# A change to a kernel

A Trainium2 kernel in raw Bass. Each change is traced through the code before it is run; then its result is given, and at the end why.

## The inputs

From the reference program:

~~~python
kernel_name = 'mk_adaln_d2_jaxref_r8_4ce3cd'
~~~

The reference program's inputs, by name, type and shape:

~~~text
L0_attn_x: float32 [1, 2048, 256]
L0_attn_slope_rate: float32 [16, 1, 1]
L0_attn_W_qkvu: float32 [1024, 256]
L0_attn_W_out: float32 [256, 256]
L0_ffn_w_gate_router: float32 [8, 256]
L0_ffn_w_gate_proj: float32 [8, 96, 256]
L0_ffn_w_up_proj: float32 [8, 96, 256]
L0_ffn_w_down_proj: float32 [8, 256, 96]
L0_c: float32 [1, 256]
L0_wmod: float32 [256, 1536]
L1_attn_W_K: float32 [16, 128, 256]
L1_attn_W_Q: float32 [16, 128, 256]
L1_attn_W_V: float32 [16, 128, 256]
L1_attn_W_O: float32 [256, 2048]
L1_ffn_gate_w: float32 [8, 256]
L1_ffn_base_gate_up: float32 [256, 1408]
L1_ffn_base_down: float32 [704, 256]
L1_ffn_expert_gate_up: float32 [8, 256, 1408]
L1_ffn_expert_down: float32 [8, 704, 256]
L1_c: float32 [1, 256]
L1_wmod: float32 [256, 1536]
~~~

## The kernel

This version passes the check below. Parts that the changes do not touch are left out, as marked.

~~~python
from contextlib import ExitStack
import concourse.bass as bass
from concourse import mybir
F32 = mybir.dt.float32
F32R = mybir.dt.float32r
I32 = mybir.dt.int32
ALU = mybir.AluOpType
ACT = mybir.ActivationFunctionType
AX = mybir.AxisListType
P = 128
LN_EPS = 1e-5
RMS_EPS = 1e-6
LEAST_GATE = 0.25
MASKED = -1e10
LOWEST = -3.0e38
class Turn:
    def __init__(self):
        self.fixed, self.round = 0, None
    def at(self):
        return self.fixed if self.round is None else self.fixed + self.round
    def next(self):
        at = self.at()
        self.fixed += 1
        return at
    def enter(self, i, per):
        self.round, self.start, self.per = i * per, self.fixed, per
    def leave(self, rounds):
        assert self.fixed == self.start + self.per, (self.fixed, self.start, self.per)
        self.fixed, self.round = self.start + self.per * rounds, None
def wait(eng, sem, value):
    if isinstance(value, int) and value <= 0:
        return
    eng.wait_ge(sem, value)
def two_blocks(nc, x_in, slope, w_qk, w_kvu, w_out0, router0, gu0, down0, c0, wmod0,
               w_k, w_q, w_v, w_o, router1, gu1, down1, c1, wmod1, out, stop=9):
    S, D = x_in.shape
    NT = S // P
    KB = D // P
    CH = 512
    NC_ = S // CH
    TC = CH // P
    H0 = slope.shape[0]
    D0 = D // H0
    STRIP = 32
    HG = P // STRIP
    G0 = H0 // HG
    H1, _, DH = w_k.shape
    E = router0.shape[1]
    ctx = ExitStack()
    with ctx:
        def sem(name):
            return ctx.enter_context(nc.semaphore(name))
        def sb(name, shape, dt=F32, where=ctx):
            return where.enter_context(nc.sbuf_tensor(name, shape, dt))
        bank = [ctx.enter_context(nc.psum_tensor(f"bank{n}", [P, 512], F32)) for n in range(8)]
        WORK, SIDE = 4, 4
# ... lines 57 to 72 left out
        def norm_buffers(where, tag):
            return (sb(f"xhat{tag}", [P, 2 * TC, D], where=where), sb(f"hf{tag}", [P, 4, CH], where=where))
# ... lines 75 to 125 left out
        F_L = [down0.shape[1], down1.shape[1]]
        FT = -(-F_L[1] // P)
        FMAX = F_L[1]
# ... lines 129 to 134 left out
        HID = 8
# ... lines 136 to 158 left out
        SLOT = 4
        def row_width(q, r):
            return (q * TC + r + 1) * P
        def row_start(q, r):
            return sum(row_width(NC_ - 2 + q % 2, a) + SLOT for a in range(r))
        prob = [sb(f"prob{n}", [P, row_start(n, TC)], where=st) for n in range(2)]
        PTR = 4
# ... lines 166 to 179 left out
        nmax = sb("nmax", [P, NC_, TC], where=st)
# ... lines 181 to 198 left out
        n_lo = [sem(f"n_lo{n}") for n in range(4)]
# ... lines 200 to 231 left out
        s_full = sem("s_full")
        s_free = sem("s_free")
        s_hi = sem("s_hi")
        s_row = sem("s_row")
        s_exp = sem("s_exp")
# ... lines 237 to 239 left out
        s_z = sem("s_z")
# ... lines 241 to 245 left out
        def mo(n):
            return ((xhat, hf), (xhat_m, hf_m), (xhat_s, hf_s), (xhat_m, hf_m))[n]
        XD = [1 + NT * a for a in (1, gu0.shape[0], H1, gu1.shape[0])]
        A_EXPS = H0 + G0 + 2
        A_BASE = 2 * 2 + NC_ * KB
        A_WORK = 2 * G0 + 6 * TC
        S_RING = 3
        HEAD_WORK = 2 * NC_ + TC * sum(range(1, NC_ + 1)) + NT // 2
        PAIR_WORK = NT // 2 + 2 * HEAD_WORK
        PAIR_SPLIT, PAIR_LOADS = 10, 7 * 16
        HEAD_PT = sum(TC * (q + 1) for q in range(NC_))
        Z_BANK = 7
        ORDER = [("K", 0, 0), ("Q", 0, 0), ("Q", 0, 1), ("V", 0, 0), ("S", 0, 0), ("Q", 0, 2), ("S", 0, 1),
                 ("Q", 0, 3), ("T", 0, 0), ("S", 0, 2), ("O", 0, 0), ("T", 0, 1), ("S", 0, 3), ("O", 0, 1),
                 ("T", 0, 2), ("K", 1, 0), ("Q", 1, 0), ("Q", 1, 1), ("O", 0, 2), ("T", 0, 3),
                 ("S", 1, 0), ("Q", 1, 2), ("O", 0, 3), ("S", 1, 1), ("Q", 1, 3),
                 ("T", 1, 0), ("S", 1, 2), ("O", 1, 0), ("T", 1, 1), ("S", 1, 3), ("O", 1, 1),
                 ("T", 1, 2), ("O", 1, 2), ("T", 1, 3), ("O", 1, 3)]
        ROWS_BY = {}
        for what, j, q in ORDER:
            if what == "S":
                ROWS_BY[j, q] = TC * (len(ROWS_BY) + 1)
        def work_of(what, q):
            return {"K": NC_, "Q": 1, "V": NT // 2, "S": TC * (q + 1), "T": 0, "O": TC // 2}[what]
        def work_behind(n):
            return sum(work_of(what, q) for what, _, q in ORDER[:n])
        assert work_behind(len(ORDER)) == PAIR_WORK and PAIR_WORK % S_RING == 0 and 2 * HEAD_PT % 4 == 0
        m_tiles = [[(f * P, min(P, F - f * P)) for f in range(-(-F // P))] for F in F_L]
        m_count = [gu0.shape[0], gu1.shape[0]]
        m_base = [A_BASE + NC_ * A_WORK + NC_ * KB]
        m_base.append(m_base[0] + m_count[0] * 2 * len(m_tiles[0]) * NC_ + 2 * NC_ * KB)
        @block.sync
        def _(sp):
            sp.dma_start(cin[:, :], c0).then_inc(c_loaded, 16)
            sp.dma_start(wmod[:, :, :], wmod0.rearrange("(k p) n -> p k n", p=P)).then_inc(wmod_loaded, 16)
            for c in range(NC_):
                sp.dma_start(x[:, c * TC:(c + 1) * TC, :],
                             x_in[c * CH:(c + 1) * CH, :].rearrange("(t p) d -> p t d", p=P)).then_inc(x_loaded[c], 16)
            sp.dma_start(nslope[:, :], slope.rearrange("h a b -> (a b) h").to_broadcast([P, H0])).then_inc(a_loaded[3], 16)
            with nc.allow_non_contiguous_dma(reason="one slope for each strip"):
                for r in range(HG):
                    sp.dma_start(nslope_s[r * STRIP:(r + 1) * STRIP, :],
                                 slope[r::HG].rearrange("h a b -> (a b) h").to_broadcast([STRIP, G0])).then_inc(a_loaded[4], 16)
            sp.dma_start(wqk[:, :, :], w_qk.rearrange("(k p) n -> p k n", p=P)).then_inc(a_loaded[0], 16)
            sp.dma_start(wkvu[:, :, :], w_kvu.rearrange("(k p) n -> p k n", p=P)).then_inc(a_loaded[1], 16)
            sp.dma_start(wo0[:, :, :], w_out0.rearrange("(k p) n -> p k n", p=P)).then_inc(a_loaded[2], 16)
            sp.wait_ge(mod_step, 5)
            sp.dma_start(cin[:, :], c1).then_inc(c_loaded, 16)
            sp.dma_start(wmod[:, :, :], wmod1.rearrange("(k p) n -> p k n", p=P)).then_inc(wmod_loaded, 16)
            def load_expert(n, e, before, before_dn):
                gu, dn, F = (gu0, gu1)[n], (down0, down1)[n], F_L[n]
                wait(sp, m_raw[n], before)
                sp.dma_start(mgu[:, :, 0:2 * F], gu[bass.ds(e, 1), :, :].rearrange("a (k p) f -> p (a k) f", p=P)).then_inc(m_gu[n], 16)
                wait(sp, m_raw[n], before_dn)
                full = F // P
                if full:
                    sp.dma_start(mdn[:, 0:full, :], dn[bass.ds(e, 1), 0:full * P, :].rearrange("a (f p) d -> p (a f) d", p=P)).then_inc(m_dn[n], 16)
                sp.dma_start(mdn[0:F - full * P, full, :], dn[bass.ds(e, 1), full * P:F, :].rearrange("a p d -> (a p) d")).then_inc(m_dn[n], 16)
            def mixture(n):
                router = (router0, router1)[n]
                sp.wait_ge(x_done[2 * n], XD[2 * n])
                sp.dma_start(rt[:, :, :], router.rearrange("(k p) e -> p k e", p=P)).then_inc(m_rt[n], 16)
                sp.wait_ge(n_lo[2 * n + 1], NC_ * KB)
                load_expert(n, 0, 0, 0)
                rounds = (m_count[n] - 1) // 2
                with sp.Fori(0, rounds) as i:
                    for half in range(2):
                        load_expert(n, 2 * i + half + 1, i * 10 + 5 * half + 2, i * 10 + 5 * half + 5)
                if m_count[n] - 2 * rounds == 2:
                    load_expert(n, m_count[n] - 1, 10 * rounds + 2, 10 * rounds + 5)
            if stop >= 1:
                mixture(0)
            if stop >= 2:
                sp.wait_ge(x_done[1], XD[1])
                def load_pair(i):
                    for j in range(2):
                        for a, w in enumerate((w_k, w_q)):
                            sp.dma_start(wkq[:, :, (2 * j + a) * DH:(2 * j + a + 1) * DH],
                                         w[bass.ds(2 * i + j, 1), :, :].rearrange("a (k p) h -> p (a k) h", p=P)).then_inc(s_w, 16)
                        sp.dma_start(wv[:, :, j * DH:(j + 1) * DH],
                                     w_v[bass.ds(2 * i + j, 1), :, :].rearrange("a (k p) h -> p (a k) h", p=P)).then_inc(s_w, 16)
                    sp.dma_start(wo[:, :, :], w_o[bass.ds(2 * i, 2), :, :].rearrange("a p d -> p a d")).then_inc(s_w, 16)
                load_pair(0)
                with sp.Fori(0, H1 // 2 - 1) as i:
                    sp.wait_ge(s_split, i * PAIR_SPLIT + PAIR_SPLIT)
                    load_pair(i + 1)
            if stop >= 3:
                mixture(1)
            last = min(stop, 3)
            sp.wait_ge(x_done[last], XD[last])
            for c in range(NC_):
                sp.dma_start(out[c * CH:(c + 1) * CH, :].rearrange("(t p) d -> p t d", p=P),
                             x[:, c * TC:(c + 1) * TC, :]).then_inc(stored, 16)
            sp.wait_ge(stored, 16 * NC_)
        @block.gpsimd
        def _(pool):
            def rounded(out_, in_):
                ones_ = one[:, :].rearrange("p (a b) -> p a b", a=1).to_broadcast(list(in_.shape))
                return pool.tensor_tensor(out_, in_, ones_, ALU.mult)
# ... lines 345 to 391 left out
            with pool.Fori(0, NC_) as i:
                pool.wait_ge(n_lo[0], KB * i + KB)
                pool.wait_ge(work_full, A_BASE + i * A_WORK)
                for k in range(KB):
# ... lines 396 to 414 left out
            def mixture(n):
# ... lines 416 to 430 left out
                T = m_count[n]
# ... lines 432 to 444 left out
            if stop >= 2:
                pool.wait_ge(x_done[1], XD[1])
                pool.memset(negmask[:, :], 0.0).then_inc(s_neg, 1)
                pool.wait_ge(s_neg, 1)
                pool.affine_select(out=negmask[:, :], in_=negmask[:, :], compare_op=ALU.is_ge, fill=MASKED,
                                   base=0, pattern=[[-1, P]], channel_multiplier=1).then_inc(s_neg, 1)
                after = {(what, j, q): work_behind(n + 1) for n, (what, j, q) in enumerate(ORDER)}
                def split_pair(pair, used):
                    at = pair * PAIR_SPLIT
                    pool.wait_ge(s_w, pair * PAIR_LOADS + PAIR_LOADS)
                    def split(hi, lo, raw, step):
                        rounded(hi, raw).then_inc(s_split, 1)
                        pool.wait_ge(s_split, at + step + 1)
                        pool.tensor_tensor(lo, raw, hi.bitcast(F32), ALU.subtract).then_inc(s_split, 1)
                    used(after["V", 0, 0])
                    split(wv_hi[:, :, :], wv_lo[:, :, :], wv[:, :, :], 0)
                    for j in range(2):
                        used(after["Q", j, NC_ - 1])
                        c = slice(2 * j * DH, (2 * j + 2) * DH)
                        split(wkq_hi[:, :, c], wkq_lo[:, :, c], wkq[:, :, c], 2 + 2 * j)
                    for j in range(2):
                        pool.tensor_tensor(wo[:, j, :], wo[:, j, :], gates[1][:, 0, :], ALU.mult).then_inc(s_split, 1)
                    pool.wait_ge(s_split, at + 8)
                    used(PAIR_WORK)
                    split(wo_hi[:, :, :], wo_lo[:, :, :], wo[:, :, :], 8)
                split_pair(0, lambda work: None)
                with pool.Fori(0, H1 // 2 - 1) as i:
                    split_pair(i + 1, lambda work: pool.wait_ge(s_full, i * PAIR_WORK + work))
            if stop >= 3:
                mixture(1)
        @block.vector
        def _(dve):
            work = Turn()
            for n in range(2):
# ... lines 479 to 494 left out
                dve.tensor_scalar(gsgn[:, :, :], g, 0.0, 2.0, ALU.is_ge, ALU.mult).then_inc(mod_step, 1)
                dve.scalar_tensor_tensor(gabs[:, :, :], g, -1.0, g, ALU.mult, ALU.max).then_inc(mod_step, 1)
                dve.wait_ge(mod_step, 5 * n + 3)
                dve.tensor_scalar(gabs[:, :, :], gabs[:, :, :], LEAST_GATE, None, ALU.max).then_inc(mod_step, 1)
                dve.wait_ge(mod_step, 5 * n + 4)
                dve.scalar_tensor_tensor(g, gsgn[:, :, :], -1.0, gabs[:, :, :], ALU.add, ALU.mult).then_inc(mod_step, 1)
            def norm(n):
                xh, hfb = mo(n)
                layer, v = n // 2, 2 * (n % 2)
                if n:
                    dve.wait_ge(x_done[n - 1], XD[n - 1])
                for t in range(NT):
                    if n == 0 and t % TC == 0:
                        dve.wait_ge(x_loaded[t // TC], 16)
                    dve.bn_stats(stats[:, t, :], x[:, t, :]).then_inc(n_step[n], 1)
                dve.wait_ge(n_step[n], NT)
                dve.tensor_tensor(msum[:, :], stats[:, :, 1], stats[:, :, 4], ALU.add).then_inc(n_step[n], 1)
                dve.tensor_tensor(mdif[:, :], stats[:, :, 1], stats[:, :, 4], ALU.subtract).then_inc(n_step[n], 1)
                dve.tensor_tensor(vsum[:, :], stats[:, :, 2], stats[:, :, 5], ALU.add).then_inc(n_step[n], 1)
                dve.wait_ge(n_step[n], NT + 3)
                dve.tensor_tensor(mdif[:, :], mdif[:, :], mdif[:, :], ALU.mult).then_inc(n_step[n], 1)
                dve.tensor_scalar(msum[:, :], msum[:, :], 0.5, None, ALU.mult).then_inc(n_step[n], 1)
                dve.wait_ge(n_step[n], NT + 4)
                dve.scalar_tensor_tensor(vsum[:, :], mdif[:, :], D / 4, vsum[:, :], ALU.mult, ALU.add).then_inc(n_step[n], 1)
                dve.wait_ge(n_std[n], 1)
                dve.reciprocal(rstd[:, :], rstd[:, :]).then_inc(n_step[n], 1)
                dve.wait_ge(n_step[n], NT + 7)
                first = work.at()
                lo_of = lambda u: (h_lo[:, u % KB, u // KB * CH:(u // KB + 1) * CH], h_hi[:, u % KB, u // KB * CH:(u // KB + 1) * CH])
                def lo_part(u):
                    lo, hi = lo_of(u)
                    dve.wait_ge(n_hi[n], u + 1)
                    dve.tensor_tensor(lo, hfb[:, u % 4, :], hi.bitcast(F32), ALU.subtract).then_inc(n_lo[n], 1)
                def turned(c):
                    for k in range(KB):
                        u, at = c * KB + k, work.next()
                        dve.wait_ge(work_full, at + 1)
                        dve.tensor_scalar(hfb[:, u % 4, :], bank[at % WORK][:, :], cols[layer][:, v + 1, k:k + 1],
                                          cols[layer][:, v, k:k + 1], ALU.mult, ALU.add).then_inc(work_free, 1)
                        if u >= 1:
                            lo_part(u - 1)
                for c in range(NC_):
                    if c >= 2:
                        dve.wait_ge(work_full, first + KB * (c - 1))
                    for t in range(c * TC, (c + 1) * TC):
                        dve.tensor_scalar(xh[:, t % (2 * TC), :], x[:, t, :], msum[:, t:t + 1], rstd[:, t:t + 1],
                                          ALU.subtract, ALU.mult).then_inc(n_xhat[n], 1)
                    if c >= 1:
                        turned(c - 1)
                turned(NC_ - 1)
                lo_part(NC_ * KB - 1)
            def tables():
                dve.wait_ge(consts, 8)
                dve.tensor_copy(lag[:, :], lag_i[:, :]).then_inc(a_tab, 1)
                dve.tensor_copy(rowf[:, :], rowi[:, :]).then_inc(a_tab, 1)
                dve.tensor_copy(endf[:, :], endi[:, :]).then_inc(a_tab, 1)
                dve.wait_ge(a_loaded[3], 16)
                dve.tensor_scalar(nslope[:, :], nslope[:, :], -1.0, None, ALU.mult).then_inc(a_tab, 1)
                dve.wait_ge(a_loaded[4], 16 * HG)
                dve.tensor_scalar(nslope_s[:, :], nslope_s[:, :], -1.0, None, ALU.mult).then_inc(a_tab, 1)
                dve.wait_ge(a_tab, 5)
                dve.tensor_scalar(lag[:, :], lag[:, :], 0.0, None, ALU.max).then_inc(a_tab, 1)
            def linear_attention():
                dve.wait_ge(a_exp, A_EXPS)
# ... lines 559 to 569 left out
                    def by_token(t):
                        at = work.next()
                        dve.wait_ge(a_ks, token(t) + 1)
                        dve.tensor_tensor(kd[:, t % 2, :, 0:D0], ksil[:, t % 2, :].rearrange("p (h d) -> p h d", d=D0),
                                          kdec[:, :].rearrange("p (h a) -> p h a", a=1).to_broadcast([P, H0, D0]), ALU.mult).then_inc(a_kd, 1)
                        dve.tensor_copy(vt[:, t % 2, :], bank[(work.fixed - 1) % WORK][:, D:2 * D]).then_inc(work_free, 1)
                        work.next()
                        dve.wait_ge(work_full, at + 2)
                        dve.tensor_copy(ut[:, t % 2, :], bank[(work.fixed - 1) % WORK][:, 0:D]).then_inc(work_free, 1)
                    def out_lo(t):
                        at = work.next()
                        dve.wait_ge(a_ohi, token(t) + 1)
                        dve.tensor_tensor(oT_lo[:, t, :], bank[(work.fixed - 1) % WORK][:, 0:D], oT_hi[:, t, :].bitcast(F32),
                                          ALU.subtract).then_inc(work_free, 1)
# ... lines 584 to 621 left out
            def mixture(n):
# ... lines 623 to 625 left out
                def done(ins):
                    step[0] += 1
                    ins.then_inc(m_top[n], 1)
                    dve.wait_ge(m_top[n], step[0])
                done(dve.tensor_copy(rt_hi[:, :, :], rt[:, :, :]))
                done(dve.tensor_tensor(rt_lo[:, :, :], rt[:, :, :], rt_hi[:, :, :].bitcast(F32), ALU.subtract))
# ... lines 632 to 656 left out
                        def lo_part():
                            u = lo.next()
                            w = tiles[f_of[0]][1]
                            f_of[0] += 1
                            dve.wait_ge(m_hi[n], u + 1)
                            s = (lo.fixed - 1) % HID
                            dve.tensor_tensor(hid_lo[0:w, s, :], hid[0:w, (lo.fixed - 1) % 2, :], hid_hi[0:w, s, :].bitcast(F32),
                                              ALU.subtract).then_inc(m_lo[n], 1)
# ... lines 665 to 701 left out
            def softmax_attention():
# ... lines 703 to 706 left out
                exps = Turn()
                dve.memset(rinv[:, :, :], 0.0).then_inc(s_free, S_RING)
                dve.memset(spare[:, :], 0.0).then_inc(x_done[2], 1)
                dve.wait_ge(s_neg, 2)
                def projected(lo, hi, scale=None):
                    u, b = work_s.next(), bank[(work_s.fixed - 1) % S_RING]
                    dve.wait_ge(s_hi, his.next() + 1)
                    src = b[:, :]
                    if len(lo.shape) == 3:
                        src = src.rearrange("p (t h) -> p t h", t=2)
                    if scale is None:
                        dve.tensor_tensor(lo, src, hi.bitcast(F32), ALU.subtract).then_inc(s_free, 1)
                    else:
                        dve.scalar_tensor_tensor(lo, src, scale, hi.bitcast(F32), ALU.mult, ALU.subtract).then_inc(s_free, 1)
                def keys(j, q):
                    for c in range(NC_):
                        projected(KT_lo[:, c * CH:(c + 1) * CH], KT_hi[:, c * CH:(c + 1) * CH])
                def queries(j, q):
                    projected(QT_lo[:, q % 2, :], QT_hi[:, q % 2, :], DH ** -0.5)
                def values(j, q):
                    for t in range(0, NT, 2):
                        projected(V_lo[:, t:t + 2, :], V_hi[:, t:t + 2, :])
                def scores(j, q):
                    p = prob[q % 2]
                    for r in range(TC):
                        at0, width = row_start(q, r), row_width(q, r)
                        for c in range(q + 1):
                            u, b = work_s.next(), bank[(work_s.fixed - 1) % S_RING]
                            dve.wait_ge(s_full, u + 1)
                            n = CH if c < q else r * P
                            if n:
                                ins = dve.tensor_scalar(p[:, at0 + c * CH:at0 + c * CH + n], b[:, 0:n], 1.0, LOWEST, ALU.mult, ALU.max,
                                                        accum_out=p[:, at0 + width + c:at0 + width + c + 1])
                            if c < q:
                                ins.then_inc(s_free, 1)
                            else:
                                dve.tensor_tensor(p[:, at0 + width - P:at0 + width], b[:, n:n + P], negmask[:, :], ALU.add).then_inc(s_free, 1)
                        dve.wait_ge(s_free, u + 1 + S_RING)
                        rows.next()
                        dve.tensor_reduce(nmax[:, q, r:r + 1], p[:, at0 + width - P:at0 + width + q + (r > 0)], AX.X, ALU.max,
                                          negate=True).then_inc(s_row, 1)
                def turned(j, q):
                    for kt in range(TC * (q + 1)):
                        r0 = max(0, kt - TC * q) * P
                        u = pt.next()
                        s = (pt.fixed - 1) % 4
                        dve.wait_ge(s_phi, u + 1)
                        dve.tensor_tensor(pT_lo[:, s, r0:CH], bank[S_RING + s][:, r0:CH], pT_hi[:, s, r0:CH].bitcast(F32),
                                          ALU.subtract).then_inc(s_plo, 1)
                    dve.wait_ge(s_zhi, z.next() + 1)
                    dve.tensor_tensor(zT_lo[:, :], bank[Z_BANK][:, :], zT_hi[:, :].bitcast(F32), ALU.subtract).then_inc(s_zlo, 1)
                def outputs(j, q):
                    e = exps.next()
                    dve.wait_ge(s_exp, ROWS_BY[j, q] + rounds_rows())
                    dve.reciprocal(rinv[:, q, :], rsum[:, q, :]).then_inc(s_inv, 1)
                    dve.wait_ge(s_inv, e + 1)
                    dve.wait_ge(x_done[2], added.at() + 1)
                    for t in range(TC):
                        if t % 2 == 0:
                            u = work_s.next()
                            dve.wait_ge(s_full, u + 1)
                            b = bank[(work_s.fixed - 1) % S_RING]
                        k = q * TC + t
                        ins = dve.scalar_tensor_tensor(x[:, k, :], b[:, t % 2 * D:(t % 2 + 1) * D], rinv[:, q, t:t + 1], x[:, k, :],
                                                       ALU.mult, ALU.add)
                        added.next()
                        ins.then_inc(x_done[2], 1)
                        if t % 2:
                            dve.wait_ge(x_done[2], added.at() + 1)
                            dve.memset(spare[:, :], 0.0).then_inc(s_free, 1)
                steps = {"K": keys, "Q": queries, "V": values, "S": scores, "T": turned, "O": outputs}
                with dve.Fori(0, H1 // 2) as i:
                    rounds_rows = lambda: i * (2 * NT)
                    work_s.enter(i, PAIR_WORK)
                    for turn, per in ((pt, 2 * HEAD_PT), (added, 2 * NT), (rows, 2 * NT), (z, 2 * NC_),
                                      (his, NT // 2 + 4 * NC_), (exps, 2 * NC_)):
                        turn.enter(i, per)
                    for what, j, q in ORDER:
                        steps[what](j, q)
                for turn in (work_s, pt, added, rows, z, his, exps):
                    turn.leave(H1 // 2)
            tables()
# ... lines 789 to 800 left out
        def _(act):
# ... lines 802 to 808 left out
            def norm(n):
                _, hfb = mo(n)
                act.wait_ge(n_step[n], NT + 6)
                act.activation(rstd[:, :], vsum[:, :], ACT.Sqrt, scale=1.0 / D, bias=eps_ln[:, :]).then_inc(n_std[n], 1)
                for u in range(NC_ * KB):
                    at = work.next()
                    act.wait_ge(work_free, at + 1)
                    act.activation(h_hi[:, u % KB, u // KB * CH:(u // KB + 1) * CH], hfb[:, u % 4, :], ACT.Copy).then_inc(n_hi[n], 1)
            def tables():
                act.wait_ge(a_tab, 6)
                for g in range(G0):
                    for r in range(HG):
                        h = g * HG + r
                        act.activation(decay[:, r, g, :], lag[:, :], ACT.Exp, scale=nslope[:, h:h + 1]).then_inc(a_exp, 1)
                for g in range(G0):
                    act.activation(qdec[:, g, :], rowf[:, :], ACT.Exp, scale=nslope_s[:, g:g + 1]).then_inc(a_exp, 1)
                act.activation(kdec[:, :], nslope[:, :], ACT.Exp, scale=endf[:, :]).then_inc(a_exp, 1)
                act.activation(bdec[:, :], nslope_s[:, :], ACT.Exp, scale=float(P)).then_inc(a_exp, 1)
# ... lines 827 to 835 left out
                    def by_token(t):
                        at = work.next()
                        act.wait_ge(work_full, at + 1)
                        act.activation(ksil[:, t % 2, :], bank[(work.fixed - 1) % WORK][:, 0:D], ACT.Silu).then_inc(a_ks, 1)
                        work.next()
                    def out_hi(t):
                        at = work.next()
                        act.wait_ge(work_full, at + 1)
                        act.activation(oT_hi[:, t, :], bank[(work.fixed - 1) % WORK][:, 0:D], ACT.Copy).then_inc(a_ohi, 1)
# ... lines 845 to 868 left out
                        def hi_part(f, at):
                            w = tiles[f][1]
                            hi.next()
                            act.wait_ge(work_free, at + 2)
                            act.activation(hid_hi[0:w, (hi.fixed - 1) % HID, :], hid[0:w, (hi.fixed - 1) % 2, :],
                                           ACT.Copy).then_inc(m_hi[n], 1)
# ... lines 875 to 897 left out
            def softmax_attention():
                work_s, pt, z, rows = Turn(), Turn(), Turn(), Turn()
                def projected(hi, scale=1.0):
                    u, b = work_s.next(), bank[(work_s.fixed - 1) % S_RING]
                    src = b[:, :]
                    if len(hi.shape) == 3:
                        src = src.rearrange("p (t h) -> p t h", t=2)
                    act.wait_ge(s_full, u + 1)
                    act.activation(hi, src, ACT.Copy, scale=scale).then_inc(s_hi, 1)
                def keys(j, q):
                    for c in range(NC_):
                        projected(KT_hi[:, c * CH:(c + 1) * CH])
                def queries(j, q):
                    projected(QT_hi[:, q % 2, :], DH ** -0.5)
                def values(j, q):
                    for t in range(0, NT, 2):
                        projected(V_hi[:, t:t + 2, :])
                def scores(j, q):
                    for r in range(TC):
                        at0, width = row_start(q, r), row_width(q, r)
                        work_s.fixed += q + 1
                        act.wait_ge(s_row, rows.next() + 1)
                        act.activation(prob[q % 2][:, at0:at0 + width], prob[q % 2][:, at0:at0 + width], ACT.Exp,
                                       bias=nmax[:, q, r:r + 1], accum_out=rsum[:, q, r:r + 1]).then_inc(s_exp, 1)
                def turned(j, q):
                    for kt in range(TC * (q + 1)):
                        r0 = max(0, kt - TC * q) * P
                        u = pt.next()
                        s = (pt.fixed - 1) % 4
                        act.wait_ge(s_pt, u + 1)
                        act.activation(pT_hi[:, s, r0:CH], bank[S_RING + s][:, r0:CH], ACT.Copy).then_inc(s_phi, 1)
                    act.wait_ge(s_z, z.next() + 1)
                    act.activation(zT_hi[:, :], bank[Z_BANK][:, :], ACT.Copy).then_inc(s_zhi, 1)
                def outputs(j, q):
                    work_s.fixed += TC // 2
                steps = {"K": keys, "Q": queries, "V": values, "S": scores, "T": turned, "O": outputs}
                with act.Fori(0, H1 // 2) as i:
                    for turn, per in ((work_s, PAIR_WORK), (pt, 2 * HEAD_PT), (z, 2 * NC_), (rows, 2 * NT)):
                        turn.enter(i, per)
                    for what, j, q in ORDER:
                        steps[what](j, q)
                for turn in (work_s, pt, z, rows):
                    turn.leave(H1 // 2)
            tables()
# ... lines 942 to 953 left out
        def _(pe):
            work = Turn()
            def work_bank():
                at = work.next()
                wait(pe, work_free, at + 1 - WORK)
                return bank[(work.fixed - 1) % WORK]
            def three(dst, lhs, rhs, first, last):
                for a, b in ((0, 0), (0, 1), (1, 0)):
                    ins = pe.matmul(dst, lhs[a], rhs[b], start=first and (a, b) == (0, 0),
                                    stop=last and (a, b) == (1, 0), skip_group_check=True)
                return ins
# ... lines 965 to 982 left out
            def norm(n):
                xh, _ = mo(n)
                for c in range(NC_):
                    pe.wait_ge(n_xhat[n], (c + 1) * TC)
                    for k in range(KB):
                        b = work_bank()
                        for t in range(TC):
                            ins = pe.transpose(b[:, t * P:(t + 1) * P], xh[:, (c * TC + t) % (2 * TC), k * P:(k + 1) * P], ident[:, :])
                        ins.then_inc(work_full, 1)
# ... lines 992 to 1007 left out
                    def by_token(t):
                        for c0_, c1_ in ((0, 2 * D), (2 * D, 3 * D)):
                            b = work_bank()
                            for k in range(KB):
                                ins = three(b[:, 0:c1_ - c0_], [h[:, k, t * P:(t + 1) * P] for h in hc],
                                            [w[:, k, c0_:c1_] for w in (wkvu_hi, wkvu_lo)], k == 0, k == KB - 1)
                            ins.then_inc(work_full, 1)
                        return work.at()
                    def turn_out(t, gated):
                        b = work_bank()
                        pe.wait_ge(work_free, gated + 1)
                        for k in range(KB):
                            ins = pe.transpose(b[:, k * P:(k + 1) * P], ou[:, t % 2, k * P:(k + 1) * P], ident[:, :])
                        ins.then_inc(work_full, 1)
                        return work.at()
# ... lines 1023 to 1067 left out
            def mixture(n):
# ... lines 1069 to 1071 left out
                pe.wait_ge(m_top[n], 2)
                pe.wait_ge(n_lo[2 * n + 1], NC_ * KB)
                for t in range(NT):
                    for k in range(KB):
# ... lines 1076 to 1119 left out
            def softmax_attention():
                work_s, pt, z, rows = Turn(), Turn(), Turn(), Turn()
                h = (h_hi, h_lo)
                pe.wait_ge(n_lo[2], NC_ * KB)
                key_at, query_at, value_at, rows_at, z_at = {}, {}, {}, {}, {}
                def ring():
                    at = work_s.next()
                    pe.wait_ge(s_free, at + 1)
                    return bank[(work_s.fixed - 1) % S_RING]
                def read(at):
                    pe.wait_ge(s_free, at + 1 + S_RING)
                def keys(j, q):
                    pe.wait_ge(s_split, rounds_of(PAIR_SPLIT) + 4 + 2 * j)
                    for c in range(NC_):
                        b = ring()
                        for k in range(KB):
                            ins = three(b[:, :], [w[:, k, 2 * j * DH:(2 * j + 1) * DH] for w in (wkq_hi, wkq_lo)],
                                        [a[:, k, c * CH:(c + 1) * CH] for a in h], k == 0, k == KB - 1)
                        ins.then_inc(s_full, 1)
                def queries(j, q):
                    b = ring()
                    query_at[j, q] = work_s.at() - 1
                    for k in range(KB):
                        ins = three(b[:, :], [w[:, k, (2 * j + 1) * DH:(2 * j + 2) * DH] for w in (wkq_hi, wkq_lo)],
                                    [a[:, k, q * CH:(q + 1) * CH] for a in h], k == 0, k == KB - 1)
                    ins.then_inc(s_full, 1)
                def values(j, q):
                    pe.wait_ge(s_split, rounds_of(PAIR_SPLIT) + 2)
                    for t in range(NT):
                        if t % 2 == 0:
                            b = ring()
                        for k in range(KB):
                            ins = three(b[:, t % 2 * 2 * DH:(t % 2 + 1) * 2 * DH], [a[:, k, t * P:(t + 1) * P] for a in h],
                                        [w[:, k, :] for w in (wv_hi, wv_lo)], t % 2 == 0 and k == 0, k == KB - 1)
                        if t % 2:
                            ins.then_inc(s_full, 1)
                    value_at[0] = work_s.at() - 1
                def scores(j, q):
                    read(query_at[j, q])
                    for r in range(TC):
                        for c in range(q + 1):
                            b = ring()
                            n = CH if c < q else (r + 1) * P
                            three(b[:, 0:n], [a[:, q % 2, r * P:(r + 1) * P] for a in (QT_hi, QT_lo)],
                                  [a[:, c * CH:c * CH + n] for a in (KT_hi, KT_lo)], True, True).then_inc(s_full, 1)
                        rows.next()
                        rows_at[j, q, r] = rows.at()
                def turn(j, q, kt, s):
                    p = prob[q % 2]
                    for r in range(max(0, kt - TC * q), TC):
                        if kt == 0:
                            pe.wait_ge(s_exp, rows_at[j, q, r])
                        at0 = row_start(q, r) + kt * P
                        ins = pe.transpose(bank[S_RING + s][:, r * P:(r + 1) * P], p[:, at0:at0 + P], ident[:, :])
                    ins.then_inc(s_pt, 1)
                def turned(j, q):
                    count, ahead = TC * (q + 1), 3
                    first = pt.fixed
                    for kt in range(min(ahead, count)):
                        turn(j, q, kt, (first + kt) % 4)
                    if q == 0:
                        read(value_at[0])
                    for kt in range(count):
                        s, r0 = (first + kt) % 4, max(0, kt - TC * q) * P
                        pe.wait_ge(s_plo, pt.next() + 1)
                        ins = three(bank[Z_BANK][:, r0:CH], [a[:, kt, j * DH:(j + 1) * DH] for a in (V_hi, V_lo)],
                                    [a[:, s, r0:CH] for a in (pT_hi, pT_lo)], kt == 0, kt == count - 1)
                        if kt + ahead < count:
                            turn(j, q, kt + ahead, (first + kt + ahead) % 4)
                    ins.then_inc(s_z, 1)
                    z.next()
                    z_at[j, q] = z.at()
                def outputs(j, q):
                    if j == 0 and q == 0:
                        pe.wait_ge(s_split, rounds_of(PAIR_SPLIT) + PAIR_SPLIT)
                    for t in range(TC):
                        if t % 2 == 0:
                            b = ring()
                        if t == 0:
                            pe.wait_ge(s_zlo, z_at[j, q])
                        ins = three(b[:, t % 2 * D:(t % 2 + 1) * D], [a[:, t * P:(t + 1) * P] for a in (zT_hi, zT_lo)],
                                    [w[:, j, :] for w in (wo_hi, wo_lo)], t % 2 == 0, True)
                        if t % 2:
                            ins.then_inc(s_full, 1)
                steps = {"K": keys, "Q": queries, "V": values, "S": scores, "T": turned, "O": outputs}
                with pe.Fori(0, H1 // 2) as i:
                    rounds_of = lambda per: i * per
                    for turn_, per in ((work_s, PAIR_WORK), (pt, 2 * HEAD_PT), (z, 2 * NC_), (rows, 2 * NT)):
                        turn_.enter(i, per)
                    for what, j, q in ORDER:
                        steps[what](j, q)
                for turn_ in (work_s, pt, z, rows):
                    turn_.leave(H1 // 2)
            norm(0)
# ... lines 1214 to 1225 left out
    def a(name):
        return np.asarray(inputs[name])
# ... lines 1228 to 1251 left out
def kernel(**inputs):
# ... lines 1253 to 1257 left out
    for name, a in arrays_of(inputs).items():
        arrays[f"in_{name}_dram"] = a
        args.append(nc.dram_tensor(f"in_{name}_dram", a.shape, mybir.dt.from_np(a.dtype), kind="ExternalInput").ap())
    shape = arrays["in_x_dram"].shape
    args.append(nc.dram_tensor("out_0_dram", shape, F32, kind="ExternalOutput").ap())
# ... lines 1263 to 1266 left out
~~~

## The check

Each version is built for the chip and then run in the instruction-level simulator with its race detector on. The run must end, and the outputs must be finite and agree with the reference within bounds. A version can fail by a data race, a semaphore race, a deadlock, NaN or inf, wrong values, a read of memory that it has not written, or a refusal by the build. The simulator fills memory that was never written with NaN and refuses most reads of bytes that still belong to an earlier tile.

## Change 1, to the kernel above

~~~diff
--- before.py
+++ after.py
@@ -255,21 +255,38 @@
         PAIR_SPLIT, PAIR_LOADS = 10, 7 * 16
         HEAD_PT = sum(TC * (q + 1) for q in range(NC_))
         Z_BANK = 7
-        ORDER = [("K", 0, 0), ("Q", 0, 0), ("Q", 0, 1), ("V", 0, 0), ("S", 0, 0), ("Q", 0, 2), ("S", 0, 1),
-                 ("Q", 0, 3), ("T", 0, 0), ("S", 0, 2), ("O", 0, 0), ("T", 0, 1), ("S", 0, 3), ("O", 0, 1),
-                 ("T", 0, 2), ("K", 1, 0), ("Q", 1, 0), ("Q", 1, 1), ("O", 0, 2), ("T", 0, 3),
-                 ("S", 1, 0), ("Q", 1, 2), ("O", 0, 3), ("S", 1, 1), ("Q", 1, 3),
-                 ("T", 1, 0), ("S", 1, 2), ("O", 1, 0), ("T", 1, 1), ("S", 1, 3), ("O", 1, 1),
-                 ("T", 1, 2), ("O", 1, 2), ("T", 1, 3), ("O", 1, 3)]
+        ORDER = [[("K", 0, 0)], [("Q", 0, 0)], [("Q", 0, 1)],
+                 [("V", 0, 0), ("S", 0, 0)], [("Q", 0, 2)],
+                 [("T", 0, 0), ("S", 0, 1)], [("Q", 0, 3)], [("O", 0, 0)],
+                 [("T", 0, 1), ("S", 0, 2)], [("Q", 1, 0)], [("O", 0, 1)],
+                 [("T", 0, 2), ("S", 0, 3)], [("K", 1, 0)], [("Q", 1, 1)], [("O", 0, 2)],
+                 [("T", 0, 3), ("S", 1, 0)], [("Q", 1, 2)], [("O", 0, 3)],
+                 [("T", 1, 0), ("S", 1, 1)], [("Q", 1, 3)], [("O", 1, 0)],
+                 [("T", 1, 1), ("S", 1, 2)], [("O", 1, 1)],
+                 [("T", 1, 2), ("S", 1, 3)], [("O", 1, 2)], [("T", 1, 3)], [("O", 1, 3)]]
+        IN_ORDER = [step for line in ORDER for step in line]
+        AHEAD = 3
+        def parts_of(what, q):
+            return {"T": TC * (q + 1), "S": TC * (q + 1), "V": NT // 2}.get(what, 1)
+        def take(steps, line):
+            runs = [(steps[what](j, q), parts_of(what, q)) for what, j, q in line]
+            most = max(n for _, n in runs)
+            for p in range(most):
+                for run, n in runs:
+                    for _ in range((p + 1) * n // most - p * n // most):
+                        next(run)
+            for run, _ in runs:
+                for _ in run:
+                    pass
         ROWS_BY = {}
-        for what, j, q in ORDER:
+        for what, j, q in IN_ORDER:
             if what == "S":
                 ROWS_BY[j, q] = TC * (len(ROWS_BY) + 1)
         def work_of(what, q):
             return {"K": NC_, "Q": 1, "V": NT // 2, "S": TC * (q + 1), "T": 0, "O": TC // 2}[what]
         def work_behind(n):
-            return sum(work_of(what, q) for what, _, q in ORDER[:n])
-        assert work_behind(len(ORDER)) == PAIR_WORK and PAIR_WORK % S_RING == 0 and 2 * HEAD_PT % 4 == 0
+            return sum(work_of(what, q) for what, _, q in IN_ORDER[:n])
+        assert work_behind(len(IN_ORDER)) == PAIR_WORK and PAIR_WORK % S_RING == 0 and 2 * HEAD_PT % 4 == 0
         m_tiles = [[(f * P, min(P, F - f * P)) for f in range(-(-F // P))] for F in F_L]
         m_count = [gu0.shape[0], gu1.shape[0]]
         m_base = [A_BASE + NC_ * A_WORK + NC_ * KB]
@@ -305,7 +322,6 @@
                 router = (router0, router1)[n]
                 sp.wait_ge(x_done[2 * n], XD[2 * n])
                 sp.dma_start(rt[:, :, :], router.rearrange("(k p) e -> p k e", p=P)).then_inc(m_rt[n], 16)
-                sp.wait_ge(n_lo[2 * n + 1], NC_ * KB)
                 load_expert(n, 0, 0, 0)
                 rounds = (m_count[n] - 1) // 2
                 with sp.Fori(0, rounds) as i:
@@ -448,7 +464,7 @@
                 pool.wait_ge(s_neg, 1)
                 pool.affine_select(out=negmask[:, :], in_=negmask[:, :], compare_op=ALU.is_ge, fill=MASKED,
                                    base=0, pattern=[[-1, P]], channel_multiplier=1).then_inc(s_neg, 1)
-                after = {(what, j, q): work_behind(n + 1) for n, (what, j, q) in enumerate(ORDER)}
+                after = {(what, j, q): work_behind(n + 1) for n, (what, j, q) in enumerate(IN_ORDER)}
                 def split_pair(pair, used):
                     at = pair * PAIR_SPLIT
                     pool.wait_ge(s_w, pair * PAIR_LOADS + PAIR_LOADS)
@@ -456,7 +472,7 @@
                         rounded(hi, raw).then_inc(s_split, 1)
                         pool.wait_ge(s_split, at + step + 1)
                         pool.tensor_tensor(lo, raw, hi.bitcast(F32), ALU.subtract).then_inc(s_split, 1)
-                    used(after["V", 0, 0])
+                    used(after["S", 0, 0])
                     split(wv_hi[:, :, :], wv_lo[:, :, :], wv[:, :, :], 0)
                     for j in range(2):
                         used(after["Q", j, NC_ - 1])
@@ -721,11 +737,14 @@
                 def keys(j, q):
                     for c in range(NC_):
                         projected(KT_lo[:, c * CH:(c + 1) * CH], KT_hi[:, c * CH:(c + 1) * CH])
+                    yield
                 def queries(j, q):
                     projected(QT_lo[:, q % 2, :], QT_hi[:, q % 2, :], DH ** -0.5)
+                    yield
                 def values(j, q):
                     for t in range(0, NT, 2):
                         projected(V_lo[:, t:t + 2, :], V_hi[:, t:t + 2, :])
+                        yield
                 def scores(j, q):
                     p = prob[q % 2]
                     for r in range(TC):
@@ -741,18 +760,23 @@
                                 ins.then_inc(s_free, 1)
                             else:
                                 dve.tensor_tensor(p[:, at0 + width - P:at0 + width], b[:, n:n + P], negmask[:, :], ALU.add).then_inc(s_free, 1)
-                        dve.wait_ge(s_free, u + 1 + S_RING)
-                        rows.next()
-                        dve.tensor_reduce(nmax[:, q, r:r + 1], p[:, at0 + width - P:at0 + width + q + (r > 0)], AX.X, ALU.max,
-                                          negate=True).then_inc(s_row, 1)
+                                dve.wait_ge(s_free, u + 1 + S_RING)
+                                rows.next()
+                                dve.tensor_reduce(nmax[:, q, r:r + 1], p[:, at0 + width - P:at0 + width + q + (r > 0)], AX.X,
+                                                  ALU.max, negate=True).then_inc(s_row, 1)
+                            yield
                 def turned(j, q):
                     for kt in range(TC * (q + 1)):
+                        if kt >= AHEAD:
+                            yield
                         r0 = max(0, kt - TC * q) * P
                         u = pt.next()
                         s = (pt.fixed - 1) % 4
                         dve.wait_ge(s_phi, u + 1)
                         dve.tensor_tensor(pT_lo[:, s, r0:CH], bank[S_RING + s][:, r0:CH], pT_hi[:, s, r0:CH].bitcast(F32),
                                           ALU.subtract).then_inc(s_plo, 1)
+                    for _ in range(AHEAD):
+                        yield
                     dve.wait_ge(s_zhi, z.next() + 1)
                     dve.tensor_tensor(zT_lo[:, :], bank[Z_BANK][:, :], zT_hi[:, :].bitcast(F32), ALU.subtract).then_inc(s_zlo, 1)
                 def outputs(j, q):
@@ -774,6 +798,7 @@
                         if t % 2:
                             dve.wait_ge(x_done[2], added.at() + 1)
                             dve.memset(spare[:, :], 0.0).then_inc(s_free, 1)
+                    yield
                 steps = {"K": keys, "Q": queries, "V": values, "S": scores, "T": turned, "O": outputs}
                 with dve.Fori(0, H1 // 2) as i:
                     rounds_rows = lambda: i * (2 * NT)
@@ -781,8 +806,8 @@
                     for turn, per in ((pt, 2 * HEAD_PT), (added, 2 * NT), (rows, 2 * NT), (z, 2 * NC_),
                                       (his, NT // 2 + 4 * NC_), (exps, 2 * NC_)):
                         turn.enter(i, per)
-                    for what, j, q in ORDER:
-                        steps[what](j, q)
+                    for line in ORDER:
+                        take(steps, line)
                 for turn in (work_s, pt, added, rows, z, his, exps):
                     turn.leave(H1 // 2)
             tables()
@@ -907,35 +932,47 @@
                 def keys(j, q):
                     for c in range(NC_):
                         projected(KT_hi[:, c * CH:(c + 1) * CH])
+                    yield
                 def queries(j, q):
                     projected(QT_hi[:, q % 2, :], DH ** -0.5)
+                    yield
                 def values(j, q):
                     for t in range(0, NT, 2):
                         projected(V_hi[:, t:t + 2, :])
+                        yield
                 def scores(j, q):
                     for r in range(TC):
                         at0, width = row_start(q, r), row_width(q, r)
-                        work_s.fixed += q + 1
+                        for c in range(q):
+                            work_s.fixed += 1
+                            yield
+                        work_s.fixed += 1
                         act.wait_ge(s_row, rows.next() + 1)
                         act.activation(prob[q % 2][:, at0:at0 + width], prob[q % 2][:, at0:at0 + width], ACT.Exp,
                                        bias=nmax[:, q, r:r + 1], accum_out=rsum[:, q, r:r + 1]).then_inc(s_exp, 1)
+                        yield
                 def turned(j, q):
                     for kt in range(TC * (q + 1)):
+                        if kt >= AHEAD:
+                            yield
                         r0 = max(0, kt - TC * q) * P
                         u = pt.next()
                         s = (pt.fixed - 1) % 4
                         act.wait_ge(s_pt, u + 1)
                         act.activation(pT_hi[:, s, r0:CH], bank[S_RING + s][:, r0:CH], ACT.Copy).then_inc(s_phi, 1)
+                    for _ in range(AHEAD):
+                        yield
                     act.wait_ge(s_z, z.next() + 1)
                     act.activation(zT_hi[:, :], bank[Z_BANK][:, :], ACT.Copy).then_inc(s_zhi, 1)
                 def outputs(j, q):
                     work_s.fixed += TC // 2
+                    yield
                 steps = {"K": keys, "Q": queries, "V": values, "S": scores, "T": turned, "O": outputs}
                 with act.Fori(0, H1 // 2) as i:
                     for turn, per in ((work_s, PAIR_WORK), (pt, 2 * HEAD_PT), (z, 2 * NC_), (rows, 2 * NT)):
                         turn.enter(i, per)
-                    for what, j, q in ORDER:
-                        steps[what](j, q)
+                    for line in ORDER:
+                        take(steps, line)
                 for turn in (work_s, pt, z, rows):
                     turn.leave(H1 // 2)
             tables()
@@ -1136,6 +1173,8 @@
                             ins = three(b[:, :], [w[:, k, 2 * j * DH:(2 * j + 1) * DH] for w in (wkq_hi, wkq_lo)],
                                         [a[:, k, c * CH:(c + 1) * CH] for a in h], k == 0, k == KB - 1)
                         ins.then_inc(s_full, 1)
+                    key_at[j] = work_s.at() - 1
+                    yield
                 def queries(j, q):
                     b = ring()
                     query_at[j, q] = work_s.at() - 1
@@ -1143,6 +1182,7 @@
                         ins = three(b[:, :], [w[:, k, (2 * j + 1) * DH:(2 * j + 2) * DH] for w in (wkq_hi, wkq_lo)],
                                     [a[:, k, q * CH:(q + 1) * CH] for a in h], k == 0, k == KB - 1)
                     ins.then_inc(s_full, 1)
+                    yield
                 def values(j, q):
                     pe.wait_ge(s_split, rounds_of(PAIR_SPLIT) + 2)
                     for t in range(NT):
@@ -1153,17 +1193,21 @@
                                         [w[:, k, :] for w in (wv_hi, wv_lo)], t % 2 == 0 and k == 0, k == KB - 1)
                         if t % 2:
                             ins.then_inc(s_full, 1)
-                    value_at[0] = work_s.at() - 1
+                            value_at[0] = work_s.at() - 1
+                            yield
                 def scores(j, q):
                     read(query_at[j, q])
+                    read(key_at[j])
                     for r in range(TC):
                         for c in range(q + 1):
                             b = ring()
                             n = CH if c < q else (r + 1) * P
                             three(b[:, 0:n], [a[:, q % 2, r * P:(r + 1) * P] for a in (QT_hi, QT_lo)],
                                   [a[:, c * CH:c * CH + n] for a in (KT_hi, KT_lo)], True, True).then_inc(s_full, 1)
-                        rows.next()
-                        rows_at[j, q, r] = rows.at()
+                            if c == q:
+                                rows.next()
+                                rows_at[j, q, r] = rows.at()
+                            yield
                 def turn(j, q, kt, s):
                     p = prob[q % 2]
                     for r in range(max(0, kt - TC * q), TC):
@@ -1173,7 +1217,7 @@
                         ins = pe.transpose(bank[S_RING + s][:, r * P:(r + 1) * P], p[:, at0:at0 + P], ident[:, :])
                     ins.then_inc(s_pt, 1)
                 def turned(j, q):
-                    count, ahead = TC * (q + 1), 3
+                    count, ahead = TC * (q + 1), AHEAD
                     first = pt.fixed
                     for kt in range(min(ahead, count)):
                         turn(j, q, kt, (first + kt) % 4)
@@ -1186,9 +1230,11 @@
                                     [a[:, s, r0:CH] for a in (pT_hi, pT_lo)], kt == 0, kt == count - 1)
                         if kt + ahead < count:
                             turn(j, q, kt + ahead, (first + kt + ahead) % 4)
-                    ins.then_inc(s_z, 1)
-                    z.next()
-                    z_at[j, q] = z.at()
+                        if kt == count - 1:
+                            ins.then_inc(s_z, 1)
+                            z.next()
+                            z_at[j, q] = z.at()
+                        yield
                 def outputs(j, q):
                     if j == 0 and q == 0:
                         pe.wait_ge(s_split, rounds_of(PAIR_SPLIT) + PAIR_SPLIT)
@@ -1201,13 +1247,14 @@
                                     [w[:, j, :] for w in (wo_hi, wo_lo)], t % 2 == 0, True)
                         if t % 2:
                             ins.then_inc(s_full, 1)
+                    yield
                 steps = {"K": keys, "Q": queries, "V": values, "S": scores, "T": turned, "O": outputs}
                 with pe.Fori(0, H1 // 2) as i:
                     rounds_of = lambda per: i * per
                     for turn_, per in ((work_s, PAIR_WORK), (pt, 2 * HEAD_PT), (z, 2 * NC_), (rows, 2 * NT)):
                         turn_.enter(i, per)
-                    for what, j, q in ORDER:
-                        steps[what](j, q)
+                    for line in ORDER:
+                        take(steps, line)
                 for turn_ in (work_s, pt, z, rows):
                     turn_.leave(H1 // 2)
             norm(0)
~~~

### Trace

1. Hunks in order.
 - `ORDER` becomes a list of lines; `IN_ORDER`, `AHEAD = 3`, `parts_of` and `take` are new. `ROWS_BY` and `work_behind` use `IN_ORDER`.
 - SP `mixture`: the wait on `n_lo[2 * n + 1]` before `load_expert(n, 0, 0, 0)` is removed (`mgu`, `mdn`).
 - Pool: the wv split waits for `after["S", 0, 0]` instead of V.
 - DVE, ACT, PE: step functions become generators. The reduce moves inside the `c == q` branch, `key_at` and `read(key_at[j])` are new, and `s_z` is incremented at the last kt.

2. Sizes. ORDER has q 0..3, so NC_=4, TC=4, NT=16. Ring banks are 0..2, transposes use 3..6, Z is 7. The new list holds K 2, Q 8, V 1, S 8, T 8, O 8 = 35 steps, as before. PAIR_WORK is therefore met: 8 + 8 + 8 + 2·40 + 16 = 120, and 120 % 3 = 0. `his` per pair is 8 + 8 + 8 = 24 = 8 + 16.

3. Do yields match `parts_of`? S yields once per (r, c), TC·(q+1) on all three engines (ACT yields q times plus once per row). V yields 8 times. PE T yields once per kt. DVE and ACT T yield for kt ≥ 3 and then three times: 1 + 3 = 4 at q=0, 13 + 3 = 16 at q=3. `next` never runs out early, and the zT part runs in the drain loop. All engines use one interleaving, so `work_s` indices agree.

4. V with S(0,0): most is 8. At p=1, 3, 5, 7 a V part is followed by an S part. `work_s` on ACT advances 1 per S part and 1 per V part, matching PE's `ring()`. `value_at[0]` is taken directly after the V part, before another index is used, so its last value is V's eighth unit. Counts in this line agree.

5. Can T and S wait in a cycle? T(0,0) with S(0,1), first T part: PE transposes kt 0..2; ACT copies them; DVE writes pT_lo for 0..2; PE then passes `pe.wait_ge(s_plo, pt.next() + 1)` for kt 0 and transposes kt 3. In part p PE needs kt p, while DVE has reached kt p+2, which PE transposed in part p-1. S parts run PE, then DVE, then ACT; `ring()` needs the DVE release three units back. Each wait points to an earlier position, or to the same position along that chain. In the drain, ACT waits `s_z` (PE's last T part), then DVE waits `s_zhi`. No cycle; the same holds for T(0,3) with S(1,0), 16 against 4.

6. Slots. Transpose kt+3 reuses the bank of kt-1, whose `s_plo` PE has already passed. ACT's pT_hi write for kt follows `s_pt`, issued after matmul kt-4; the Trainium skill's TensorE page says matmuls complete in program order. Bank 7 restarts in the next T only after the O in between, with `pe.wait_ge(s_zlo, z_at[j, q])`. Every adjacent pair of T has its O between, including the wrap through O(1,3). Accumulation in bank 7 interleaves with scores in banks 0..2; the Trainium skill's PSUM page limits what a first matmul clears to its own bank, so partial sums survive.

7. `prob[q % 2]`: S(0,1) writes prob1 while T(0,0) reads prob0; S(0,2) writes prob0 after s_full of units issued behind T(0,0)'s transposes. S(1,0) uses prob0 while T(0,3) uses prob1. Parities differ in every shared line.

8. QT slots: Q(0,2) follows S(0,0), Q(0,3) follows S(0,1), Q(1,0) follows S(0,2), Q(1,1) follows S(0,3), Q(1,2) follows S(1,0), Q(1,3) follows S(1,1). Each overwrite comes behind the last score that reads that slot.

9. Q(1,0) now precedes K(1,0), and only `keys` waits `s_split` for 4 + 2j = 6. Does Q(1,0) read unsplit weights? O(0,0) earlier on PE waits `rounds_of(PAIR_SPLIT) + PAIR_SPLIT`, 10, which includes 6. Closed there. With Q(1,0) before K(1,0), `read(query_at)` no longer implies the keys are written; `read(key_at[j])` waits for the last K unit's DVE release.

10. Pool reuse: after S(0,0) the count is 4+1+1+8+4 = 18; the last V unit is number 17, so wv is free. Last readers of wkq for j are Q(0,3) and Q(1,3), both later than their K. The waits stay correct.

11. rsum, rinv: S(1,0) overwrites rsum row 0 after O(0,0); S(1,1) comes after O(0,3). ACT's write waits on `s_row`, incremented by DVE behind its reciprocal, which itself waited on `s_inv`. `ROWS_BY` follows the S order, unchanged. The moved reduce still has `dve.wait_ge(s_free, u + 1 + S_RING)` directly ahead, with that part's own u.

12. The removed SP wait. It held the first mgu/mdn load until norm(2n+1) had finished with `xhat_m` and `hf_m`. Consumers still wait on `m_gu` and `m_dn` as far as printed, so no data dependency on the load is lost. The remaining `sp.wait_ge(x_done[2 * n], XD[2 * n])` orders the load behind the attention's last x update. Does mgu or mdn share bytes with xhat_m or hf_m? The allocation lines 129 to 134 and 136 to 158 are left out. `norm_buffers(where, tag)` takes a scope per use, which fits separate buffers beside the mixture's weights, but does not prove it. If they shared bytes, DVE's norm writes would race with the DMA.

13. A second side of it: at n=1, x_done[2] reaches XD[2] at the last add, and one `dve.memset(spare[:, :], 0.0)` follows. If spare lay under mgu or mdn, that write would be unordered with the load. The place of spare is not printed either. Neither overlap can be shown from the printed lines.

14. Weighing. The interleaving closes on counters, slots and waits. The riskiest access is the first expert load running beside norm(2n+1); the printed line still ordering it is the x_done wait, enough if mgu and mdn are disjoint from the norm's buffers. No printed line shows sharing, so a pass is expected, with a data race on mgu or mdn as the main alternative.

Verdict before the run: it passes the check (chance of passing: 66 in 100).

### Result

The version passed the check.

## Why change 1 passed

A near version failed with a data race:

~~~text
RaceCondition: Single-core race (core 0)
WRITE(prob0) without proper synchronization with prior op READ(prob0) which is PE instruction #2339, but this WRITE is only synchronized with PE instructions through #2335.
Prior Instruction I-6828 :  PE Matmult wait:S[s_exp]>=R[PE_tmp_6825] out=[dt.float32@bank3_set:[[512, 128], [1, 128]]] in=[dt.float32@ident_set:[[128, 128], [1, 128]], dt.float32@prob0_set:[[5392, 128], [1, 128]]] start_tensor_calc=True stop_tensor_calc=True is_transpose=True tile_size=(128, 128) tile_position=(0, 0) 
[cut]
~~~

From that version to this one:

~~~diff
--- before.py
+++ after.py
@@ -257,12 +257,12 @@
         Z_BANK = 7
         ORDER = [[("K", 0, 0)], [("Q", 0, 0)], [("Q", 0, 1)],
-                 [("V", 0, 0), ("S", 0, 0)], [("Q", 0, 2)], [("S", 0, 1)], [("Q", 0, 3)],
-                 [("T", 0, 0), ("S", 0, 2)], [("O", 0, 0)],
-                 [("T", 0, 1), ("S", 0, 3)], [("K", 1, 0)], [("O", 0, 1)], [("Q", 1, 0)], [("Q", 1, 1)],
-                 [("T", 0, 2), ("S", 1, 0)], [("Q", 1, 2)], [("O", 0, 2)],
-                 [("T", 0, 3), ("S", 1, 1)], [("Q", 1, 3)], [("O", 0, 3)],
-                 [("T", 1, 0), ("S", 1, 2)], [("O", 1, 0)],
-                 [("T", 1, 1), ("S", 1, 3)], [("O", 1, 1)],
-                 [("T", 1, 2)], [("O", 1, 2)], [("T", 1, 3)], [("O", 1, 3)]]
+                 [("V", 0, 0), ("S", 0, 0)], [("Q", 0, 2)],
+                 [("T", 0, 0), ("S", 0, 1)], [("Q", 0, 3)], [("O", 0, 0)],
+                 [("T", 0, 1), ("S", 0, 2)], [("Q", 1, 0)], [("O", 0, 1)],
+                 [("T", 0, 2), ("S", 0, 3)], [("K", 1, 0)], [("Q", 1, 1)], [("O", 0, 2)],
+                 [("T", 0, 3), ("S", 1, 0)], [("Q", 1, 2)], [("O", 0, 3)],
+                 [("T", 1, 0), ("S", 1, 1)], [("Q", 1, 3)], [("O", 1, 0)],
+                 [("T", 1, 1), ("S", 1, 2)], [("O", 1, 1)],
+                 [("T", 1, 2), ("S", 1, 3)], [("O", 1, 2)], [("T", 1, 3)], [("O", 1, 3)]]
         IN_ORDER = [step for line in ORDER for step in line]
         AHEAD = 3
@@ -1174,4 +1174,5 @@
                                         [a[:, k, c * CH:(c + 1) * CH] for a in h], k == 0, k == KB - 1)
                         ins.then_inc(s_full, 1)
+                    key_at[j] = work_s.at() - 1
                     yield
                 def queries(j, q):
@@ -1197,4 +1198,5 @@
                 def scores(j, q):
                     read(query_at[j, q])
+                    read(key_at[j])
                     for r in range(TC):
                         for c in range(q + 1):
~~~

The easiest place to break is `prob[q % 2]`. S overwrites it on DVE and ACT while PE transposes may still read the same half.

In this version every line that pairs T with S uses T of one q and S of the next, or `("T", 0, 3), ("S", 1, 0)`, so the parities differ. S(0,2) writes prob0 three lines of `ORDER` after T(0,0). DVE's write waits for `dve.wait_ge(s_full, u + 1)`, and that score matmul stands behind T(0,0)'s transposes on PE. The Trainium skill's TensorE page says matmuls complete in program order.

The near version paired `("T", 0, 0), ("S", 0, 2)`: both use prob0. There `take` spreads 4 T parts over 12 S parts, so two S parts go out before the first transposes. The s_full that DVE awaits for those parts therefore stands ahead of the reads it must follow.

The message shows such a read: a transpose of prob0 into bank3, waiting on `s_exp`, which only the kt 0 transposes do. The write was synchronised only through #2335, short of #2339. The pair is likely T(0,0) with S(0,2); the message does not name it.

The deciding rule, no unordered overwrite of a buffer still being read, comes from the message; the parity comes from the code. The `key_at` lines concern the keys, not prob0.

On a chip. No chip run of this version is shown, and a pass in the simulator leaves that open.

The trace in hindsight. The forecast was right. Step 7 decided it: "Parities differ in every shared line", with S(0,2) placed behind T(0,0)'s transposes; the near run fails on exactly that buffer. Step 11 is loose where it says that the reciprocal waited on `s_inv`: the reciprocal waits on `s_exp` and increments `s_inv`, and DVE waits on `s_inv` after it.

Recounted and holding: 120 work units, 35 steps, 16 parts for T at q=3, and 18 against 17 for the wv release.

Steps 12 and 13 rested on left-out allocation lines. The pass settles, for the simulator, that no unordered overlap of `mgu` or `mdn` with the norm's buffers or `spare` was found after the removed `n_lo` wait; it does not show why.

To carry over. When steps that share an alternating buffer are interleaved on several engines, check for each shared line that reader and writer pick different halves, and that the signal releasing the writer is issued behind the last read of its half.
